# A change to a kernel

A Trainium2 kernel in raw Bass. Each change is traced through the code before it is run; then its result is given, and at the end why.

## The inputs

The reference program's inputs, by name, type and shape:

~~~text
L0_attn_hidden_states: float32 [2, 512, 512]
L0_attn_in_proj_w: float32 [18560, 512]
L0_attn_conv_w: float32 [10240, 1, 4]
L0_attn_conv_b: float32 [10240]
L0_attn_dt_bias: float32 [128]
L0_attn_A_log: float32 [128]
L0_attn_D: float32 [128]
L0_attn_norm_weight: float32 [8192]
L0_attn_out_proj_w: float32 [512, 8192]
L0_ffn_W: float32 [512, 512]
L0_ffn_b: float32 [512]
L0_ffn_A: float32 [64, 512]
L0_ffn_B: float32 [512, 64]
L0_ffn_gate_w: float32 [4, 512]
L0_ffn_gate_b: float32 [4]
~~~

## The kernel

This version passes the check below. Parts that the changes do not touch are left out, as marked.

~~~python
from contextlib import ExitStack
import numpy as np
import concourse.bass as bass
from concourse import mybir
F32 = mybir.dt.float32
F32R = mybir.dt.float32r
ALU = mybir.AluOpType
ACT = mybir.ActivationFunctionType
AXX = mybir.AxisListType.X
P = 128
NB, L, HID = 2, 512, 512
HEADS, HD, STATE, GROUPS, TAPS = 128, 64, 128, 8, 4
INTER = HEADS * HD
GN = GROUPS * STATE
KT = HID // P
NJ = L // P
NS = NJ - 1
STEPS = INTER // P
PER_GROUP = STEPS // GROUPS
EPS = 1e-5
RANKS = (8, 16, 32, 64)
MAXR = RANKS[-1]
NR = len(RANKS)
AG = MAXR + NR
UNITS = 2 * GROUPS + STEPS
LOADS = GROUPS + STEPS
NPAR = 7
SERIES = [1.0 / (2 * k + 1) for k in range(8)]
# ... lines 29 to 31 left out
PRO_DVE_VAR = 2 * NJ + 1
PRO_DVE_XN = PRO_DVE_VAR + NJ
PRO_DVE_XT = PRO_DVE_XN + NJ
PRO_DVE_ABS = PRO_DVE_XT + 2
PRO_DVE_AG = PRO_DVE_ABS + 2
PRO_DVE_SC = PRO_DVE_AG + 4
PRO_DVE_CS = PRO_DVE_SC + 15
PRO_DVE_DTT = PRO_DVE_CS + 1
PRO_DVE_UM = PRO_DVE_DTT + 16
PRO_DVE_DTD = PRO_DVE_UM + 1
PRO_DVE_UT = PRO_DVE_DTD + 1
PRO_DVE = PRO_DVE_UT + NJ
CONST, SCALED = 6, 3
CR = 4
def mixer_kernel(nc, x, w_step, w_bc, w_dt, w_out, par, headpar, w_ffn, w_ag, w_b, b_ffn, b_gate, out):
    with ExitStack() as ctx:
        def sb(name, shape, dt=F32):
            return ctx.enter_context(nc.sbuf_tensor(name, shape, dt))
        def sem(name):
            return ctx.enter_context(nc.semaphore(name))
        cs_dram = nc.dram_tensor("cs_rows", [NB, HEADS, L], F32, kind="Internal").ap()
        ec_dram = nc.dram_tensor("ec_rows", [NB, HEADS, L], F32, kind="Internal").ap()
        ident = sb("ident", [P, P])
        causal = sb("causal", [P, P])
        ones = sb("ones", [P, 1])
        chunked = sb("chunked", [P, L])
        par_sb = sb("par_sb", [P, UNITS, NPAR])
        hp = sb("hp", [P, 2])
        nA = sb("nA", [P, 2])
        w_b_sb = sb("w_b_sb", [MAXR, HID])
        b_row = sb("b_row", [P, HID])
        bg_row = sb("bg_row", [P, NR])
        minus_half = sb("minus_half", [P, NJ])
        xTh = sb("xTh", [P, NB, KT, L], F32R)
        xTl = sb("xTl", [P, NB, KT, L], F32R)
        gt = sb("gt", [P, GROUPS, L])
# ... lines 68 to 87 left out
        S = sb("S", [P, NS, P])
# ... lines 89 to 125 left out
        def bank(name):
            return ctx.enter_context(nc.psum_tensor(name, [P, L], F32))
        bo = [bank(f"bo{j}") for j in range(NJ)]
        bh, bg, bt, by = bank("bh"), bank("bg"), bank("bt"), bank("by")
        bank_b, bank_c = (bh, bt), (bg, by)
        ld_const, const_ok, scaled = sem("ld_const"), sem("const_ok"), sem("scaled")
        ld_x, ld_pw = [sem(f"ld_x{i}") for i in range(NB)], sem("ld_pw")
        ld_raw = [sem(f"ld_raw{i}") for i in range(2)]
        ld_rawo = [sem(f"ld_rawo{i}") for i in range(2)]
        ld_cs = [sem(f"ld_cs{i}") for i in range(2)]
        ld_ec = [sem(f"ld_ec{i}") for i in range(2)]
        st_cs, st_out = sem("st_cs"), sem("st_out")
        pv, pa, pp, pe_ = sem("pro_dve"), sem("pro_act"), sem("pro_pool"), sem("pro_pe")
        a_tap, a_th, a_tg, a_rl, a_ex, a_s1, a_xh, a_sq, a_wh, a_wn, a_woh, a_bt = (sem(n) for n in (
            "a_tap", "a_th", "a_tg", "a_rl", "a_ex", "a_s1", "a_xh", "a_sq", "a_wh", "a_wn", "a_woh", "a_bt"))
        p_wl, p_wol, p_xl, p_sqa, p_rr = (sem(n) for n in ("p_wl", "p_wol", "p_xl", "p_sqa", "p_rr"))
        v_tap, v_h2, v_x, v_xd, v_m, v_s, v_y1, v_off, v_add, v_xg, v_sg, v_g, v_ms, v_acc = (sem(n) for n in (
            "v_tap", "v_h2", "v_x", "v_xd", "v_m", "v_s", "v_y1", "v_off", "v_add", "v_xg", "v_sg", "v_g", "v_ms",
            "v_acc"))
        t_b, t_c, t_gm, t_bt, t_hs, t_g, t_t, t_st, t_d, t_off, t_out, t_ss = (sem(n) for n in (
            "t_b", "t_c", "t_gm", "t_bt", "t_hs", "t_g", "t_t", "t_st", "t_d", "t_off", "t_out", "t_ss"))
        def did(n, per=1, k=None):
            return n * per + (CR + (per if k is None else k))
        def landed(n):
            return 16 * (n // 2 + 1)
        def squares(b, m):
            return CR + (b * STEPS + m + 1) - (b * STEPS + m) // PER_GROUP - 1
        def start(eng, sems):
            for s in sems:
                eng.sem_inc(s, CR)
        def has(m):
            return 0 <= m < STEPS
        def chunk(c):
            return slice(P * c, P * (c + 1))
        block = ctx.enter_context(nc.Block())
        @block.sync
        def _(sp):
            def load_x(b):
                sp.dma_start(acc[:, b], x[b].rearrange("(j p) d -> p j d", p=P)).then_inc(ld_x[b], 16)
            load_x(0)
            sp.dma_start(par_sb[:, :, :], par).then_inc(ld_const, 16)
            sp.dma_start(hp[:, :], headpar).then_inc(ld_const, 16)
            sp.dma_start(w_b_sb[:, :], w_b).then_inc(ld_const, 16)
            sp.dma_start(b_row[:, :], b_ffn.unsqueeze(0).broadcast_to([P, HID])).then_inc(ld_const, 16)
            sp.dma_start(bg_row[:, :], b_gate.unsqueeze(0).broadcast_to([P, NR])).then_inc(ld_const, 16)
            def load_pair(n, src):
                sp.wait_ge(p_wl, did(n - 2))
                sp.dma_start(raw[:, n % 2, :], src).then_inc(ld_raw[n % 2], 16)
            for b in range(NB):
                sp.wait_ge(p_wol, did(b * STEPS - 1))
                sp.dma_start(raw_o[:, 0, :], w_dt).then_inc(ld_pw, 16)
                sp.dma_start(raw_o[:, 1, 0:KT * AG], w_ag).then_inc(ld_pw, 16)
                sp.wait_ge(t_d, did(b * STEPS - 1))
                sp.dma_start(raw_f, w_ffn).then_inc(ld_pw, 16)
                for g in range(GROUPS):
                    load_pair(b * LOADS + g, w_bc[g])
                    if b == 0 and g == 1:
                        load_x(1)
                sp.wait_ge(pv, b * PRO_DVE + PRO_DVE_CS)
                sp.dma_start(cs_dram[b], csT).then_inc(st_cs, 16)
                sp.wait_ge(pa, b * PRO_ACT + ACT_E)
                sp.dma_start(ec_dram[b], ecT).then_inc(st_cs, 16)
                sp.wait_ge(st_cs, b * 32 + 32)
                for m in range(-2, STEPS):
                    n = b * STEPS + m
                    if has(m + 2):
                        load_pair(b * LOADS + GROUPS + m + 2, w_step[m + 2])
                    if has(m):
                        sp.wait_ge(p_wol, did(n - 2))
                        sp.dma_start(raw_o[:, m % 2, :], w_out[m]).then_inc(ld_rawo[m % 2], 16)
                    if has(m + 1):
                        sp.wait_ge(a_ex, did(n - 1))
                        sp.dma_start(cs_row[:, (m + 1) % 2, :, :].rearrange("p h l -> p (h l)"),
                                     cs_dram[b:b + 1, 2 * m + 2:2 * m + 4, :].rearrange("a h l -> a (h l)")
                                     .broadcast_to([P, 2 * L])).then_inc(ld_cs[(m + 1) % 2], 16)
                    if has(m):
                        sp.wait_ge(v_off, did(n - 2))
                        for h in range(2):
                            sp.dma_start(ec_row[HD * h:HD * (h + 1), m % 2, :],
                                         ec_dram[b, 2 * m + h:2 * m + h + 1, P:L].broadcast_to([HD, NS * P])) \
                                .then_inc(ld_ec[m % 2], 16)
                sp.wait_ge(v_acc, did(b * GROUPS + (GROUPS - 1), NJ))
                sp.dma_start(out[b].rearrange("(j p) d -> p j d", p=P), acc[:, b, :, :]).then_inc(st_out, 16)
            sp.wait_ge(st_out, NB * 16)
        @block.scalar
        def _(act):
            start(act, (a_tap, a_th, a_tg, a_rl, a_ex, a_s1, a_xh, a_sq, a_wh, a_wn, a_woh, a_bt))
            act.wait_ge(ld_const, 80)
            act.activation(nA[:, 0:1], hp[:, 1:2], ACT.Exp).then_inc(scaled, 1)
            def split_hi(n):
                act.wait_ge(ld_raw[n % 2], landed(n))
                act.activation(wh[:, n % 2, :], raw[:, n % 2, :], ACT.Copy).then_inc(a_wh, 1)
            def last_tap(un, u, src):
                act.wait_ge(v_h2, did(un - 2))
                act.activation(cv[:, u, :], src[:, :], ACT.Identity, bias=par_sb[:, un % UNITS, TAPS:TAPS + 1],
                               scale=par_sb[:, un % UNITS, TAPS - 1:TAPS]).then_inc(a_tap, 1)
            def tanh_conv(un, u, dst):
                act.wait_ge(v_tap, did(un, 3))
                act.activation(dst[:, :], cv[:, u, :], ACT.Tanh, scale=0.5).then_inc(a_th, 1)
            def rises(b, m, h):
                for j in range(NJ):
                    e = act.activation(mt[:, m % 2, h, chunk(j)], cs_row[:, m % 2, h, chunk(j)], ACT.Relu,
                                       bias=cs_tok[:, b, j, 2 * m + h:2 * m + h + 1], scale=-1.0)
                e.then_inc(a_rl, 1)
            for b in range(NB):
                act.wait_ge(ld_pw, b * 48 + 48)
                act.wait_ge(t_out, did(b * STEPS - 1))
                act.activation(woh[:, 0, :], raw_o[:, 0, :], ACT.Copy).then_inc(pa, 1)
                act.activation(woh[:, 1, 0:KT * AG], raw_o[:, 1, 0:KT * AG], ACT.Copy).then_inc(pa, 1)
                act.activation(whf[b], raw_f, ACT.Copy).then_inc(pa, 1)
                for g in range(2):
                    split_hi(b * LOADS + g)
# ... lines 238 to 241 left out
                act.wait_ge(pv, b * PRO_DVE + PRO_DVE_ABS)
                act.activation(de, dab, ACT.Exp, scale=-1.0).then_inc(pa, 1)
                act.wait_ge(pv, b * PRO_DVE + PRO_DVE_SC)
                act.activation(ex[:, :, :], sc[:, :, :], ACT.Exp).then_inc(pa, 1)
# ... lines 246 to 251 left out
                for g in range(GROUPS + 1):
                    if g < GROUPS:
                        act.wait_ge(t_b, did(b * GROUPS + g))
                        last_tap(b * UNITS + 2 * g, 0, bank_b[g % 2])
                        act.wait_ge(t_c, did(b * GROUPS + g))
                        last_tap(b * UNITS + 2 * g + 1, 1, bank_c[g % 2])
                    if g < GROUPS:
                        split_hi(b * LOADS + g + 2)
                    if g < GROUPS:
                        tanh_conv(b * UNITS + 2 * g, 0, bank_b[g % 2])
                        tanh_conv(b * UNITS + 2 * g + 1, 1, bank_c[g % 2])
                    if g >= 1:
                        act.wait_ge(t_bt, did(b * GROUPS + g - 1))
                        act.activation(btok[:, g - 1], bo[3][:, 0:NS * P].rearrange("p (c k) -> p c k", c=NS),
                                       ACT.Copy).then_inc(a_bt, 1)
                    if g == 4:
                        act.wait_ge(pe_, b * PRO_PE + PE_CS)
                        act.activation(cs_tok[:, b], bo[0][:, :].rearrange("p (j h) -> p j h", j=NJ), ACT.Copy)
                        act.activation(dt_tok[:, b], bo[1][:, :].rearrange("p (j h) -> p j h", j=NJ), ACT.Copy) \
                            .then_inc(pa, 1)
                    if g == 5:
                        act.wait_ge(pe_, b * PRO_PE + PE_TABD)
                        act.activation(dd_tok[:, b], bo[0][:, 0:NS * P].rearrange("p (j h) -> p j h", j=NS), ACT.Copy)
                        act.activation(cd_bc[:, b], bo[1][:, 0:(NS - 1) * P].rearrange("p (j h) -> p j h", j=NS - 1),
                                       ACT.Copy).then_inc(pa, 1)
                for m in range(-2, STEPS + 2):
                    n, un, u = b * STEPS + m, b * UNITS + 2 * GROUPS + m, m % 2
                    if has(m - 2):
                        act.wait_ge(v_xg, did(n - 2))
                        act.wait_ge(t_out, did(n - 4))
                        act.activation(xh[:, u, :], xg[:, u, :], ACT.Copy).then_inc(a_xh, 1)
                        if (m - 2) % PER_GROUP == 0:
                            act.wait_ge(t_ss, did((n - 2) // PER_GROUP - 1))
                            act.activation(sqa[:, :], xg[:, u, :], ACT.Square).then_inc(a_sq, 1)
                        else:
                            act.wait_ge(p_sqa, squares(b, m - 3))
                            act.activation(sq[:, :], xg[:, u, :], ACT.Square).then_inc(a_sq, 1)
                    if has(m):
                        act.wait_ge(ld_cs[u], landed(n))
# ... lines 291 to 294 left out
                    if has(m - 1):
                        act.wait_ge(t_st, did(n - 1))
                        act.wait_ge(t_off, did(n - 2))
                        act.activation(S[:, 0, :], bt[:, 0:P], ACT.Copy).then_inc(a_s1, 1)
                    if has(m):
                        rises(b, m, 1)
                        tanh_conv(un, u, bh)
                        act.wait_ge(a_rl, did(n, 2))
                        act.activation(mt[:, u], mt[:, u], ACT.Exp, scale=-1.0).then_inc(a_ex, 1)
                    if has(m - 1):
                        act.wait_ge(ld_rawo[1 - u], landed(n - 1))
                        act.activation(raw_o[:, 1 - u, :], raw_o[:, 1 - u, :], ACT.Identity,
                                       scale=par_sb[:, 2 * GROUPS + m - 1, 6:7]).then_inc(a_wn, 1)
                    if has(m):
                        act.wait_ge(t_g, did(n))
                        act.wait_ge(v_sg, did(n - 1))
                        act.activation(tg[:, :], bg[:, :], ACT.Tanh, scale=0.5).then_inc(a_tg, 1)
                    if has(m - 1):
                        act.wait_ge(a_wn, did(n - 1))
                        act.wait_ge(t_out, did(n - 3))
                        act.activation(woh[:, 1 - u, :], raw_o[:, 1 - u, :], ACT.Copy).then_inc(a_woh, 1)
                    if m >= 0 and has(m + 2):
                        act.wait_ge(t_g, did(n))
                        split_hi(b * LOADS + GROUPS + m + 2)
        @block.gpsimd
        def _(pool):
            start(pool, (p_wl, p_wol, p_xl, p_sqa, p_rr))
            pool.memset(ident[:, :], 0.0).then_inc(const_ok, 1)
            pool.memset(causal[:, :], 0.25).then_inc(const_ok, 1)
            pool.memset(ones[:, :], 1.0).then_inc(const_ok, 1)
            pool.memset(minus_half[:, :], -0.5).then_inc(const_ok, 1)
            pool.memset(chunked[:, :], 1.0).then_inc(const_ok, 1)
            pool.wait_ge(const_ok, 5)
            pool.affine_select(out=ident[:, :], in_=ident[:, :], compare_op=ALU.not_equal, fill=1.0, base=0,
                               pattern=[[-1, P]], channel_multiplier=1)
            pool.affine_select(out=causal[:, :], in_=causal[:, :], compare_op=ALU.is_ge, fill=0.0, base=0,
                               pattern=[[1, P]], channel_multiplier=-1)
            pool.memset(chunked[:, :].rearrange("p (j c) -> p j c", j=NJ)[:, :, 0:1], 0.0).then_inc(const_ok, 1)
            def scale_consts():
                pool.wait_ge(scaled, 1)
                pool.tensor_scalar(nA[:, 1:2], nA[:, 0:1], -1.0, 1.0, ALU.mult, ALU.mult).then_inc(scaled, 1)
                pool.tensor_scalar(par_sb[:, :, 5:6], par_sb[:, :, 5:6], 0.5, 1.0, ALU.mult, ALU.mult) \
                    .then_inc(scaled, 1)
            def pieces(width):
                return [slice(c, c + 256) for c in range(0, width, 256)]
            def split_lo(n):
                pool.wait_ge(a_wh, did(n))
                for part in pieces(2 * KT * P):
                    e = pool.tensor_tensor(wl[:, n % 2, part], raw[:, n % 2, part], wh[:, n % 2, part].bitcast(F32),
                                           ALU.subtract)
                e.then_inc(p_wl, 1)
            def rms(g):
                pool.wait_ge(v_ms, did(g))
                pool.tensor_tensor(rr[:, :], ms[:, :], minus_half[:, :], ALU.pow).then_inc(p_rr, 1)
            for b in range(NB):
                pool.wait_ge(pv, b * PRO_DVE + PRO_DVE_VAR)
                pool.tensor_tensor(rstd[:, :], ve[:, :], minus_half[:, :], ALU.pow).then_inc(pp, 1)
                if b == 0:
                    pool.wait_ge(ld_const, 80)
                    scale_consts()
                pool.wait_ge(pa, b * PRO_ACT + ACT_FFN)
                pool.tensor_tensor(wol[:, 0, :], raw_o[:, 0, :], woh[:, 0, :].bitcast(F32), ALU.subtract) \
                    .then_inc(pp, 1)
                pool.tensor_tensor(wol[:, 1, 0:KT * AG], raw_o[:, 1, 0:KT * AG],
                                   woh[:, 1, 0:KT * AG].bitcast(F32), ALU.subtract).then_inc(pp, 1)
                pool.tensor_tensor(wlf[b], raw_f, whf[b].bitcast(F32), ALU.subtract).then_inc(pp, 1)
                for g in range(GROUPS):
                    split_lo(b * LOADS + g)
                    if g == 1:
                        pool.wait_ge(pv, b * PRO_DVE + PRO_DVE_XN)
                        for j in range(NJ):
                            e = pool.tensor_tensor(acc[:, b, j, :], acc[:, b, j, :], b_row[:, :], ALU.add)
                        e.then_inc(pp, 1)
                for m in range(-2, STEPS + 2):
                    n, u = b * STEPS + m, m % 2
                    if m - 2 >= PER_GROUP and (m - 2) % PER_GROUP == 0:
                        rms((n - 2) // PER_GROUP - 1)
                    if has(m - 2):
                        pool.wait_ge(a_xh, did(n - 2))
                        for part in pieces(L):
                            e = pool.tensor_tensor(xl[:, u, part], xg[:, u, part], xh[:, u, part].bitcast(F32),
                                                   ALU.subtract)
                        e.then_inc(p_xl, 1)
                        if (m - 2) % PER_GROUP:
                            pool.wait_ge(a_sq, did(n - 2))
                            pool.wait_ge(p_sqa, squares(b, m - 3))
                            for part in pieces(L):
                                e = pool.tensor_tensor(sqa[:, part], sqa[:, part], sq[:, part], ALU.add)
                            e.then_inc(p_sqa, 1)
                    if has(m - 1):
                        pool.wait_ge(a_woh, did(n - 1))
                        for part in pieces(HID):
                            e = pool.tensor_tensor(wol[:, 1 - u, part], raw_o[:, 1 - u, part],
                                                   woh[:, 1 - u, part].bitcast(F32), ALU.subtract)
                        e.then_inc(p_wol, 1)
                    if has(m + 2):
                        split_lo(b * LOADS + GROUPS + m + 2)
                rms(b * GROUPS + (GROUPS - 1))
        @block.tensor
        def _(pe):
            start(pe, (t_b, t_c, t_gm, t_bt, t_hs, t_g, t_t, t_st, t_d, t_off, t_out, t_ss))
            pe.wait_ge(const_ok, CONST)
            def three(dst, lhs, rhs, stop=True):
                pairs = [(lhs[a], rhs[c]) for a, c in ((0, 0), (0, 1), (1, 0))]
                for n, (a, c) in enumerate(pairs):
                    for k in range(KT):
                        mm = pe.matmul(dst, a(k), c(k), start=(n == 0 and k == 0),
                                       stop=(stop and n == 2 and k == KT - 1))
                return mm
            def weights(w, u, kind):
                return lambda k: w[:, u, (kind * KT + k) * P:(kind * KT + k + 1) * P]
            def tokens(t, b, j=None):
                return lambda k: t[:, b, k, :] if j is None else t[:, b, k, chunk(j)]
            def project(dst, b, u, kind):
                return three(dst[:, :], (weights(wh, u, kind), weights(wl, u, kind)), (tokens(xTh, b), tokens(xTl, b)))
            for b in range(NB):
                pe.wait_ge(v_acc, did(b * GROUPS - 1, NJ))
                pe.wait_ge(pv, b * PRO_DVE + PRO_DVE_XN)
                for j in range(NJ):
# ... lines 414 to 417 left out
                pe.wait_ge(pp, b * PRO_POOL + POOL_DT)
                pe.wait_ge(v_sg, did(b * STEPS - 1))
                three(bg[:, :], tuple((lambda k, w=w: w[:, 0, chunk(k)]) for w in (woh, wol)),
                      (tokens(xTh, b), tokens(xTl, b))).then_inc(pe_, 1)
                pe.wait_ge(pp, b * PRO_POOL + POOL_AG)
                pe.wait_ge(v_h2, did(b * UNITS - 1))
                for j in range(NJ):
                    mm = three(bh[:, AG * j:AG * (j + 1)], (tokens(xTh, b, j), tokens(xTl, b, j)),
# ... lines 426 to 432 left out
                for g in range(GROUPS + 1):
                    if g < GROUPS:
                        pe.wait_ge(p_wl, did(b * LOADS + g))
                        if g == 0:
                            pe.wait_ge(pv, b * PRO_DVE + PRO_DVE_AG)
                        elif g == 1:
                            pe.wait_ge(v_off, did(b * STEPS - 1))
                        else:
                            pe.wait_ge(v_h2, did(b * UNITS + 2 * g - 4))
                        project(bank_b[g % 2], b, g % 2, 0).then_inc(t_b, 1)
                        if g == 1:
                            pe.wait_ge(pv, b * PRO_DVE + PRO_DVE_UT)
                        elif g >= 2:
                            pe.wait_ge(v_h2, did(b * UNITS + 2 * g - 3))
                        project(bank_c[g % 2], b, g % 2, 1).then_inc(t_c, 1)
                    if g == 0:
                        pe.wait_ge(pv, b * PRO_DVE + PRO_DVE_UM)
                        pe.wait_ge(v_ms, did(b * GROUPS - 1))
                        for j in range(NJ):
                            mm = pe.transpose(by[0:MAXR, chunk(j)], um[:, j, :], ident[:, :])
# ... lines 453 to 462 left out
                    if g == 5:
                        pe.wait_ge(pa, b * PRO_ACT + ACT_TAB)
                        for c in range(NS):
                            pe.transpose(bo[0][:, chunk(c)], dtd[:, chunk(c)], ident[:, :])
                        for c in range(1, NS):
                            mm = pe.matmul(bo[1][:, chunk(c - 1)],
                                           ecT[:, P * c + P - 1:P * c + P].broadcast_to([P, P]),
                                           ident[:, :], start=True, stop=True)
                        mm.then_inc(pe_, 1)
                    if g >= 1:
                        n, u = b * GROUPS + g - 1, (g - 1) % 2
                        if g == 1:
                            pe.wait_ge(pv, b * PRO_DVE + PRO_DVE)
                        pe.wait_ge(v_h2, did(b * UNITS + 2 * g - 1))
                        pe.wait_ge(v_g, did(n - 1))
                        for j in range(NJ):
                            mm = pe.matmul(bo[2][:, chunk(j)], h2[:, u, chunk(j)], ct[:, g - 1, chunk(j)],
                                           start=True, stop=True)
                        mm.then_inc(t_gm, 1)
                        pe.wait_ge(a_bt, did(n - 1))
                        for c in range(NS):
                            mm = pe.transpose(bo[3][:, chunk(c)], h2[:, u, chunk(c)], ident[:, :])
                        mm.then_inc(t_bt, 1)
                for m in range(STEPS + 2):
                    n, un, u = b * STEPS + m, b * UNITS + 2 * GROUPS + m, m % 2
                    if has(m):
                        pe.wait_ge(p_wl, did(b * LOADS + GROUPS + m))
                        pe.wait_ge(v_h2, did(un - 1 if m else un - 4))
                        project(bh, b, u, 0).then_inc(t_hs, 1)
                    if has(m - 1):
                        g = (m - 1) % GROUPS
                        pe.wait_ge(v_xd, did(n - 1))
                        pe.wait_ge(v_x, did(n - 1))
                        if m == 1:
                            pe.wait_ge(a_bt, did(b * GROUPS + (GROUPS - 1)))
                        for c in range(NS):
                            mm = pe.matmul(bt[:, chunk(c)], btok[:, g, c, :], xd[:, c, :], start=True, stop=True)
                        mm.then_inc(t_st, 1)
                        pe.wait_ge(v_m, did(n - 1))
                        pe.wait_ge(v_xg, did(n - 2))
                        if m - 1 >= PER_GROUP and (m - 3) % PER_GROUP == PER_GROUP - 1:
                            pe.wait_ge(v_ms, did((n - 3) // PER_GROUP))
                        for j in range(NJ):
                            for h in range(2):
# ... lines 507 to 509 left out
                    if has(m):
                        pe.wait_ge(v_sg, did(n - 1))
                        if m == 0:
                            pe.wait_ge(v_h2, did(un - 3))
                        project(bg, b, u, 1).then_inc(t_g, 1)
                    if has(m - 1):
                        pe.wait_ge(v_s, did(n - 1, 4))
                        for c in range(NS):
                            mm = pe.matmul(bt[:, chunk(c)], S[:, c, :], ct[:, g, chunk(c + 1)], start=True, stop=True)
                        mm.then_inc(t_off, 1)
                    if has(m - 2):
                        first = (m - 2) % PER_GROUP == 0
                        pe.wait_ge(p_xl, did(n - 2))
                        pe.wait_ge(p_wol, did(n - 2))
                        if m == 2:
                            pe.wait_ge(a_bt, did(b * GROUPS + (GROUPS - 1)))
                            pe.wait_ge(v_g, did(b * GROUPS + (GROUPS - 1)))
                        for j in range(NJ):
                            if first and m > 2:
                                pe.wait_ge(v_acc, did((n - 2) // PER_GROUP - 1, NJ, j + 1))
                            for k, (a, c) in enumerate(((xh, woh), (xh, wol), (xl, woh))):
                                mm = pe.matmul(bo[j][:, :], a[:, u, chunk(j)], c[:, u, :], start=(first and k == 0),
                                               stop=False, skip_group_check=True)
                        mm.then_inc(t_out, 1)
                    if has(m):
                        pe.wait_ge(v_h2, did(un))
                        pe.wait_ge(v_off, did(n - 1))
                        for j in range(NJ):
                            mm = pe.transpose(bt[:, chunk(j)], h2[:, u, chunk(j)], ident[:, :])
                        mm.then_inc(t_t, 1)
                    if has(m - 2) and (m - 2) % PER_GROUP == PER_GROUP - 1:
                        pe.wait_ge(p_sqa, squares(b, m - 2))
                        pe.wait_ge(v_xg, did(min(n - 1, b * STEPS + STEPS - 1)))
                        for j in range(NJ):
                            mm = pe.matmul(by[:, j:j + 1], sqa[:, chunk(j)], ones[:, 0:1], start=True, stop=True)
                        mm.then_inc(t_ss, 1)
        @block.vector
        def _(dve):
            start(dve, (v_tap, v_h2, v_x, v_xd, v_m, v_s, v_y1, v_off, v_add, v_xg, v_sg, v_g, v_ms, v_acc))
            def tap(un, u, src, k):
                if k == 1:
                    dve.wait_ge(a_tap, did(un))
                else:
                    dve.wait_ge(v_tap, did(un, 3, k - 1))
                dve.scalar_tensor_tensor(out=cv[:, u, k:], in0=src[:, 0:L - k],
                                         scalar=par_sb[:, un % UNITS, TAPS - 1 - k:TAPS - k], in1=cv[:, u, k:],
                                         op0=ALU.mult, op1=ALU.add).then_inc(v_tap, 1)
            def silu_conv(un, u, src, dst):
                dve.wait_ge(a_th, did(un))
                dve.scalar_tensor_tensor(out=dst, in0=src[:, :], scalar=1.0, in1=cv[:, u, :],
                                         op0=ALU.add, op1=ALU.mult).then_inc(v_h2, 1)
            def mean_square(g):
                dve.wait_ge(t_ss, did(g))
                dve.tensor_scalar(ms[:, :], by[:, 0:NJ], 1.0 / (INTER // GROUPS), 4 * EPS, ALU.mult, ALU.add) \
                    .then_inc(v_ms, 1)
            def add_group(b, g):
                dve.wait_ge(p_rr, did(g))
                dve.wait_ge(t_out, did(g * PER_GROUP + (PER_GROUP - 1)))
                for j in range(NJ):
                    dve.scalar_tensor_tensor(out=acc[:, b, j, :], in0=bo[j][:, :], scalar=rr[:, j:j + 1],
                                             in1=acc[:, b, j, :], op0=ALU.mult, op1=ALU.add).then_inc(v_acc, 1)
            def next_state(b, i, c):
                for h in range(2):
                    cols = slice(HD * h, HD * (h + 1))
                    dve.scalar_tensor_tensor(out=S[:, c, cols], in0=S[:, c - 1, cols],
                                             scalar=cd_bc[:, b, c - 1, 2 * i + h:2 * i + h + 1],
                                             in1=bt[:, P * c + HD * h:P * c + HD * (h + 1)],
                                             op0=ALU.mult, op1=ALU.add).then_inc(v_s, 1)
            def prologue(b):
                done = [0]
                def tick(ins):
                    done[0] += 1
                    ins.then_inc(pv, 1)
                def link(ins):
                    tick(ins)
                    dve.wait_ge(pv, b * PRO_DVE + done[0])
# ... lines 586 to 594 left out
                dve.wait_ge(pp, b * PRO_POOL + POOL_RSTD)
                dve.wait_ge(v_m, did(b * STEPS - 1))
                for j in range(NJ):
                    link(dve.tensor_scalar(xn[:, j, :], acc[:, b, j, :], mv[:, j, 0:1], rstd[:, j:j + 1],
# ... lines 599 to 604 left out
                assert done[0] == PRO_DVE_XT
                dve.wait_ge(const_ok, CONST)
                dve.wait_ge(scaled, SCALED)
                dve.wait_ge(pe_, b * PRO_PE + PE_DT)
                dve.wait_ge(a_ex, did(b * STEPS - 1))
                dve.wait_ge(a_sq, did(b * STEPS - 1))
                dve.wait_ge(p_xl, did(b * STEPS - 1))
                dve.wait_ge(t_ss, did(b * GROUPS - 1))
                link(dve.tensor_scalar(dv, bg[:, :], hp[:, 0:1], None, ALU.add))
# ... lines 614 to 667 left out
            for b in range(NB):
                prologue(b)
                for g in range(GROUPS + 1):
                    un = b * UNITS + 2 * g
                    if g < GROUPS:
                        for k in range(1, TAPS):
                            tap(un, 0, bank_b[g % 2], k)
                        for k in range(1, TAPS):
                            tap(un + 1, 1, bank_c[g % 2], k)
                    if g == 1:
                        dve.wait_ge(pe_, b * PRO_PE + PE_LORA)
                        dve.wait_ge(pp, b * PRO_POOL + POOL_ACC)
                        for j in range(NJ):
                            dve.tensor_tensor(acc[:, b, j, :], bo[j][:, :], acc[:, b, j, :], ALU.add).then_inc(pv, 1)
                    if g < GROUPS:
                        silu_conv(un, 0, bank_b[g % 2], h2[:, g % 2, :])
                        silu_conv(un + 1, 1, bank_c[g % 2], ct[:, g, :])
                    if g >= 1:
                        dve.wait_ge(t_gm, did(b * GROUPS + g - 1))
                        dve.tensor_tensor(gt[:, g - 1, :].rearrange("p (j c) -> p j c", j=NJ),
                                          bo[2][:, :].rearrange("p (j c) -> p j c", j=NJ),
                                          causal[:, :].unsqueeze(1).broadcast_to([P, NJ, P]), ALU.mult) \
                            .then_inc(v_g, 1)
                for m in range(STEPS + 2):
                    n, un, u = b * STEPS + m, b * UNITS + 2 * GROUPS + m, m % 2
                    ended = (n - 2) // PER_GROUP - 1 if m - 2 >= PER_GROUP and (m - 2) % PER_GROUP == 0 else None
                    if ended is not None:
                        mean_square(ended)
                    heads = slice(2 * m - 2, 2 * m)
                    if has(m - 1):
                        dve.wait_ge(t_t, did(n - 1))
                        dve.wait_ge(t_st, did(n - 2))
                        if m == 1:
                            dve.wait_ge(pa, b * PRO_ACT + ACT_TABD)
                        dve.tensor_tensor(xd[:, :, :].rearrange("p j (h c) -> p j h c", h=2),
                                          bt[:, 0:NS * P].rearrange("p (j h c) -> p j h c", j=NS, h=2),
                                          dd_tok[:, b, :, heads].unsqueeze(3).broadcast_to([P, NS, 2, HD]),
                                          ALU.mult).then_inc(v_xd, 1)
                        dve.wait_ge(t_d, did(n - 2))
                        dve.tensor_tensor(xt[:, :, :].rearrange("p j (h c) -> p j h c", h=2),
                                          bt[:, :].rearrange("p (j h c) -> p j h c", j=NJ, h=2),
                                          dt_tok[:, b, :, heads].unsqueeze(3).broadcast_to([P, NJ, 2, HD]),
                                          ALU.mult).then_inc(v_x, 1)
                    if has(m):
                        tap(un, u, bh, 1)
                    if has(m - 1):
                        dve.wait_ge(a_s1, did(n - 1))
                        next_state(b, m - 1, 1)
                    if has(m):
                        tap(un, u, bh, 2)
                        tap(un, u, bh, 3)
                    if has(m - 1):
                        dve.wait_ge(v_s, did(n - 1, 4, 2))
                        next_state(b, m - 1, 2)
                        dve.wait_ge(t_d, did(n - 1))
                        dve.scalar_tensor_tensor(out=by[:, :], in0=h2[:, 1 - u, :],
                                                 scalar=par_sb[:, 2 * GROUPS + m - 1, 5:6], in1=by[:, :],
                                                 op0=ALU.mult, op1=ALU.add).then_inc(v_y1, 1)
                    if ended is not None:
                        add_group(b, ended)
                    if has(m):
                        dve.wait_ge(t_t, did(n - 2))
                        silu_conv(un, u, bh, h2[:, u, :])
                        dve.wait_ge(a_tg, did(n))
                        dve.scalar_tensor_tensor(out=sg[:, u, :], in0=tg[:, :], scalar=1.0, in1=bg[:, :],
                                                 op0=ALU.add, op1=ALU.mult).then_inc(v_sg, 1)
                    if has(m - 1):
                        dve.wait_ge(t_off, did(n - 1))
                        dve.wait_ge(ld_ec[1 - u], 2 * landed(n - 1))
                        dve.tensor_tensor(yo[:, :], bt[:, 0:NS * P], ec_row[:, 1 - u, :], ALU.mult).then_inc(v_off, 1)
                        dve.wait_ge(v_off, did(n - 1))
                        dve.wait_ge(v_y1, did(n - 1))
                        dve.tensor_tensor(by[:, P:], by[:, P:], yo[:, :], ALU.add).then_inc(v_add, 1)
                        dve.wait_ge(v_add, did(n - 1))
                        dve.wait_ge(p_xl, did(n - 3))
                        dve.wait_ge(a_sq, did(n - 3))
                        dve.tensor_tensor(xg[:, 1 - u, :], by[:, :], sg[:, 1 - u, :], ALU.mult).then_inc(v_xg, 1)
                    if has(m):
                        dve.wait_ge(a_ex, did(n))
                        dve.wait_ge(v_g, did(b * GROUPS + min(m, GROUPS - 1)))
                        dve.tensor_tensor(mt[:, u], mt[:, u],
                                          gt[:, m % GROUPS, :].unsqueeze(1).broadcast_to([P, 2, L]),
                                          ALU.mult).then_inc(v_m, 1)
                mean_square(b * GROUPS + (GROUPS - 1))
                add_group(b, b * GROUPS + (GROUPS - 1))
_HEADS = [h for i in range(STEPS) for h in (16 * (i // 8) + i % 8, 16 * (i // 8) + i % 8 + 8)]
_INS = ["x", "w_step", "w_bc", "w_dt", "w_out", "par", "headpar", "w_ffn", "w_ag", "w_b", "b_ffn", "b_gate"]
def kernel(**inputs):
    import concourse.bacc as bacc
    from concourse.bass_utils import run_bass_kernel_spmd as run
    np_ = {k.split("_", 1)[1]: np.asarray(v) for k, v in inputs.items()}
    at = {k: np_[k] for k in np_}
# ... lines 760 to 762 left out
    def by_d(rows):
        return rows.reshape(-1, P, KT, P).transpose(0, 3, 2, 1)
# ... lines 765 to 786 left out
    for name in _INS:
        a = np.ascontiguousarray(given[name])
        arrays[f"in_{name}"] = a
        args.append(nc.dram_tensor(f"in_{name}", a.shape, F32, kind="ExternalInput").ap())
    out = nc.dram_tensor("out_dram", (NB, L, HID), F32, kind="ExternalOutput").ap()
# ... lines 792 to 795 left out
~~~

## The check

Each version is built for the chip and then run in the instruction-level simulator with its race detector on. The run must end, and the outputs must be finite and agree with the reference within bounds. A version can fail by a data race, a semaphore race, a deadlock, NaN or inf, wrong values, a read of memory that it has not written, or a refusal by the build. The simulator fills memory that was never written with NaN and refuses most reads of bytes that still belong to an earlier tile.

## Change 1, to the kernel above

~~~diff
--- before.py
+++ after.py
@@ -41,7 +41,7 @@
 PRO_DVE_DTD = PRO_DVE_UM + 1
 PRO_DVE_UT = PRO_DVE_DTD + 1
 PRO_DVE = PRO_DVE_UT + NJ
-CONST, SCALED = 6, 3
+CONST, SCALED = 5, 3
 CR = 4
 def mixer_kernel(nc, x, w_step, w_bc, w_dt, w_out, par, headpar, w_ffn, w_ag, w_b, b_ffn, b_gate, out):
     with ExitStack() as ctx:
@@ -52,7 +52,6 @@
         cs_dram = nc.dram_tensor("cs_rows", [NB, HEADS, L], F32, kind="Internal").ap()
         ec_dram = nc.dram_tensor("ec_rows", [NB, HEADS, L], F32, kind="Internal").ap()
         ident = sb("ident", [P, P])
-        causal = sb("causal", [P, P])
         ones = sb("ones", [P, 1])
         chunked = sb("chunked", [P, L])
         par_sb = sb("par_sb", [P, UNITS, NPAR])
@@ -138,9 +137,10 @@
         pv, pa, pp, pe_ = sem("pro_dve"), sem("pro_act"), sem("pro_pool"), sem("pro_pe")
         a_tap, a_th, a_tg, a_rl, a_ex, a_s1, a_xh, a_sq, a_wh, a_wn, a_woh, a_bt = (sem(n) for n in (
             "a_tap", "a_th", "a_tg", "a_rl", "a_ex", "a_s1", "a_xh", "a_sq", "a_wh", "a_wn", "a_woh", "a_bt"))
-        p_wl, p_wol, p_xl, p_sqa, p_rr = (sem(n) for n in ("p_wl", "p_wol", "p_xl", "p_sqa", "p_rr"))
-        v_tap, v_h2, v_x, v_xd, v_m, v_s, v_y1, v_off, v_add, v_xg, v_sg, v_g, v_ms, v_acc = (sem(n) for n in (
-            "v_tap", "v_h2", "v_x", "v_xd", "v_m", "v_s", "v_y1", "v_off", "v_add", "v_xg", "v_sg", "v_g", "v_ms",
+        a_g = sem("a_g")
+        p_g, p_wl, p_wol, p_xl, p_sqa, p_rr = (sem(n) for n in ("p_g", "p_wl", "p_wol", "p_xl", "p_sqa", "p_rr"))
+        v_tap, v_h2, v_x, v_xd, v_m, v_s, v_y1, v_off, v_add, v_xg, v_sg, v_ms, v_acc = (sem(n) for n in (
+            "v_tap", "v_h2", "v_x", "v_xd", "v_m", "v_s", "v_y1", "v_off", "v_add", "v_xg", "v_sg", "v_ms",
             "v_acc"))
         t_b, t_c, t_gm, t_bt, t_hs, t_g, t_t, t_st, t_d, t_off, t_out, t_ss = (sem(n) for n in (
             "t_b", "t_c", "t_gm", "t_bt", "t_hs", "t_g", "t_t", "t_st", "t_d", "t_off", "t_out", "t_ss"))
@@ -209,7 +209,7 @@
             sp.wait_ge(st_out, NB * 16)
         @block.scalar
         def _(act):
-            start(act, (a_tap, a_th, a_tg, a_rl, a_ex, a_s1, a_xh, a_sq, a_wh, a_wn, a_woh, a_bt))
+            start(act, (a_g, a_tap, a_th, a_tg, a_rl, a_ex, a_s1, a_xh, a_sq, a_wh, a_wn, a_woh, a_bt))
             act.wait_ge(ld_const, 80)
             act.activation(nA[:, 0:1], hp[:, 1:2], ACT.Exp).then_inc(scaled, 1)
             def split_hi(n):
@@ -261,6 +261,8 @@
                         tanh_conv(b * UNITS + 2 * g, 0, bank_b[g % 2])
                         tanh_conv(b * UNITS + 2 * g + 1, 1, bank_c[g % 2])
                     if g >= 1:
+                        act.wait_ge(t_gm, did(b * GROUPS + g - 1))
+                        act.activation(gt[:, g - 1, :], bo[2][:, :], ACT.Copy, scale=0.25).then_inc(a_g, 1)
                         act.wait_ge(t_bt, did(b * GROUPS + g - 1))
                         act.activation(btok[:, g - 1], bo[3][:, 0:NS * P].rearrange("p (c k) -> p c k", c=NS),
                                        ACT.Copy).then_inc(a_bt, 1)
@@ -318,17 +320,14 @@
                         split_hi(b * LOADS + GROUPS + m + 2)
         @block.gpsimd
         def _(pool):
-            start(pool, (p_wl, p_wol, p_xl, p_sqa, p_rr))
+            start(pool, (p_g, p_wl, p_wol, p_xl, p_sqa, p_rr))
             pool.memset(ident[:, :], 0.0).then_inc(const_ok, 1)
-            pool.memset(causal[:, :], 0.25).then_inc(const_ok, 1)
             pool.memset(ones[:, :], 1.0).then_inc(const_ok, 1)
             pool.memset(minus_half[:, :], -0.5).then_inc(const_ok, 1)
             pool.memset(chunked[:, :], 1.0).then_inc(const_ok, 1)
-            pool.wait_ge(const_ok, 5)
+            pool.wait_ge(const_ok, 4)
             pool.affine_select(out=ident[:, :], in_=ident[:, :], compare_op=ALU.not_equal, fill=1.0, base=0,
                                pattern=[[-1, P]], channel_multiplier=1)
-            pool.affine_select(out=causal[:, :], in_=causal[:, :], compare_op=ALU.is_ge, fill=0.0, base=0,
-                               pattern=[[1, P]], channel_multiplier=-1)
             pool.memset(chunked[:, :].rearrange("p (j c) -> p j c", j=NJ)[:, :, 0:1], 0.0).then_inc(const_ok, 1)
             def scale_consts():
                 pool.wait_ge(scaled, 1)
@@ -358,8 +357,14 @@
                 pool.tensor_tensor(wol[:, 1, 0:KT * AG], raw_o[:, 1, 0:KT * AG],
                                    woh[:, 1, 0:KT * AG].bitcast(F32), ALU.subtract).then_inc(pp, 1)
                 pool.tensor_tensor(wlf[b], raw_f, whf[b].bitcast(F32), ALU.subtract).then_inc(pp, 1)
-                for g in range(GROUPS):
-                    split_lo(b * LOADS + g)
+                for g in range(GROUPS + 2):
+                    if g < GROUPS:
+                        split_lo(b * LOADS + g)
+                    if g >= 2:
+                        pool.wait_ge(a_g, did(b * GROUPS + g - 2))
+                        scores = gt[:, g - 2, :].rearrange("p (j c) -> p j c", j=NJ)
+                        pool.affine_select(out=scores, in_=scores, compare_op=ALU.is_ge, fill=0.0, base=0,
+                                           pattern=[[0, NJ], [1, P]], channel_multiplier=-1).then_inc(p_g, 1)
                     if g == 1:
                         pool.wait_ge(pv, b * PRO_DVE + PRO_DVE_XN)
                         for j in range(NJ):
@@ -474,7 +479,7 @@
                         if g == 1:
                             pe.wait_ge(pv, b * PRO_DVE + PRO_DVE)
                         pe.wait_ge(v_h2, did(b * UNITS + 2 * g - 1))
-                        pe.wait_ge(v_g, did(n - 1))
+                        pe.wait_ge(a_g, did(n - 1))
                         for j in range(NJ):
                             mm = pe.matmul(bo[2][:, chunk(j)], h2[:, u, chunk(j)], ct[:, g - 1, chunk(j)],
                                            start=True, stop=True)
@@ -523,7 +528,7 @@
                         pe.wait_ge(p_wol, did(n - 2))
                         if m == 2:
                             pe.wait_ge(a_bt, did(b * GROUPS + (GROUPS - 1)))
-                            pe.wait_ge(v_g, did(b * GROUPS + (GROUPS - 1)))
+                            pe.wait_ge(a_g, did(b * GROUPS + (GROUPS - 1)))
                         for j in range(NJ):
                             if first and m > 2:
                                 pe.wait_ge(v_acc, did((n - 2) // PER_GROUP - 1, NJ, j + 1))
@@ -545,7 +550,7 @@
                         mm.then_inc(t_ss, 1)
         @block.vector
         def _(dve):
-            start(dve, (v_tap, v_h2, v_x, v_xd, v_m, v_s, v_y1, v_off, v_add, v_xg, v_sg, v_g, v_ms, v_acc))
+            start(dve, (v_tap, v_h2, v_x, v_xd, v_m, v_s, v_y1, v_off, v_add, v_xg, v_sg, v_ms, v_acc))
             def tap(un, u, src, k):
                 if k == 1:
                     dve.wait_ge(a_tap, did(un))
@@ -682,12 +687,6 @@
                     if g < GROUPS:
                         silu_conv(un, 0, bank_b[g % 2], h2[:, g % 2, :])
                         silu_conv(un + 1, 1, bank_c[g % 2], ct[:, g, :])
-                    if g >= 1:
-                        dve.wait_ge(t_gm, did(b * GROUPS + g - 1))
-                        dve.tensor_tensor(gt[:, g - 1, :].rearrange("p (j c) -> p j c", j=NJ),
-                                          bo[2][:, :].rearrange("p (j c) -> p j c", j=NJ),
-                                          causal[:, :].unsqueeze(1).broadcast_to([P, NJ, P]), ALU.mult) \
-                            .then_inc(v_g, 1)
                 for m in range(STEPS + 2):
                     n, un, u = b * STEPS + m, b * UNITS + 2 * GROUPS + m, m % 2
                     ended = (n - 2) // PER_GROUP - 1 if m - 2 >= PER_GROUP and (m - 2) % PER_GROUP == 0 else None
@@ -744,7 +743,7 @@
                         dve.tensor_tensor(xg[:, 1 - u, :], by[:, :], sg[:, 1 - u, :], ALU.mult).then_inc(v_xg, 1)
                     if has(m):
                         dve.wait_ge(a_ex, did(n))
-                        dve.wait_ge(v_g, did(b * GROUPS + min(m, GROUPS - 1)))
+                        dve.wait_ge(p_g, did(b * GROUPS + min(m, GROUPS - 1)))
                         dve.tensor_tensor(mt[:, u], mt[:, u],
                                           gt[:, m % GROUPS, :].unsqueeze(1).broadcast_to([P, 2, L]),
                                           ALU.mult).then_inc(v_m, 1)
~~~

### Trace

1. Diff in order.
 - `CONST` goes from 6 to 5.
 - Buffer `causal` is dropped.
 - Semaphores `a_g` and `p_g` are added and `v_g` is dropped. The `start` lists follow.
 - ACT, blocks `g >= 1`: waits `t_gm`, copies `bo[2]` times 0.25 into `gt[:, g-1]`, increments `a_g`.
 - Pool constants: four memsets, wait 4, one `affine_select` fewer.
 - Pool group loop: `GROUPS + 2` trips. For `g >= 2` it waits `a_g`, then does an in-place `affine_select` on `gt[:, g-2]` and increments `p_g`.
 - PE: two waits move from `v_g` to `a_g`.
 - DVE: the multiply into `gt` and its `t_gm` wait go. The `mt` multiply waits `p_g`.

2. Constants. Four memsets give `const_ok` 4, `pool.wait_ge(const_ok, 4)` needs all of them, and the last `chunked` memset brings 5. `CONST` 5 is reached only by that last increment. It follows the `ident` select on the in-order Pool queue, and both touch each core's own partitions. The printed lines leave no reader of `causal`.

3. Semaphore arithmetic. `did(n)` is n + 5, and `start` adds 4. For n = 0, `pe.wait_ge(a_g, did(-1))` needs 4, met by the start alone. Group 0 then needs 5, group 7 needs 12, batch 1 group 7 needs 20. ACT increments `a_g` once per group, 8 per batch, so it ends at 20. Pool increments `p_g` for g = 2..9, groups 0..7, also 8 per batch. Each semaphore has one incrementing engine, so no other increment can meet its wait.

4. Values. Old: `bo[2]` times `causal`, with 0.25 where c - p >= 0 and 0 elsewhere. New: ACT Copy with `scale=0.25`, then keep where 0·j + c - p >= 0, fill 0. `pattern=[[0, NJ], [1, P]]` matches the view `[P, 4, 128]` and restarts c at every chunk, as the old broadcast did. The Trainium skill's ScalarE page gives func(scale·in + bias). The skill's ScalarE activation tables page says Copy gets its own operand handling in the back end without saying what that is. A plain immediate scale remains a small risk.

5. Engine legality. ACT reads PSUM and writes fp32 SBUF. Pool touches only `gt`, in SBUF, never `bo[2]`. Each Pool core reads and writes its own 16 partitions in place, so cores do not depend on each other. The input of each select is guarded by `a_g` for that group: Pool g = 2 needs 5, g = 9 needs 12.

6. Bank `bo[2]`. PE writes group n after `a_g` of n - 1, and ACT reads after `t_gm` of n. At g = 1 PE also waits `pv` for `PRO_DVE`, whose last NJ ticks are the DVE adds reading `bo[0..3]`. So DVE is out of the bank before PE writes group 0. At m = 2 PE waits `a_g` of group 7 before the output sums enter `bo[2]`. No two engines meet there.

7. Removed wait: did DVE's `t_gm` also protect `h2`? `silu_conv` at g + 1 writes `h2[:, (g+1) % 2]`, the half that PE reads for group g - 1 in both the score matmuls and the `bo[3]` transposes. Take g = 1: DVE at trip 2 overwrites `h2[:, 0]`, read by PE trip 1. DVE first waits `a_th` for unit 4. ACT issues that tanh in trip 2, after its trip 1 waits `t_gm` of 0 and `t_bt` of 0. `t_bt` comes from the last reader of that half. The chain PE, ACT, DVE replaces the removed wait. For the last: `silu_conv` at m = 0 writes `h2[:, 0]` after the tanh of unit 16, issued after ACT trip 8 waited `t_bt` of 7. At m = 1, `h2[:, 1]` was last read by group 7, covered by the same wait.

8. `gt` across batches. Previously DVE both wrote and read it. Now ACT in batch 1 trip 1 overwrites `gt[:, 0]`, which DVE read in the `mt` multiplies of batch 0, the last such read at m = 56 (56 % 8 = 0). ACT waits `t_gm` of n = 8, and PE waited there on `pv` for 2·`PRO_DVE`. Those ticks come after the prologue's `dve.wait_ge(v_m, did(b * STEPS - 1))`, that is, after all `v_m` of batch 0. Slices 1 to 7 are written later still. The old Pool selects also precede, since DVE waited `p_g` before those multiplies.

9. `gt` read in the batch. DVE at m waits `p_g` for `min(m, 7)` and reads `gt[:, m % 8]`. m = 0 needs 5 with slice 0; m = 7 needs 12 with slice 7; m = 8 reads slice 0 with 12 already reached. Each slice has been both copied and masked.

10. Could the Pool waits close a cycle? Pool g = 2 emits `split_lo(2)` first, then waits `a_g` of 0. That needs ACT trip 1, PE trip 1 (`p_wl` of 1) and `pv` at `PRO_DVE`. The latter needs `POOL_ACC`, issued at Pool g = 1. In the middle, Pool g = 5 waits `a_g` of 3, from ACT trip 4, which needs PE trip 4 and `p_wl` of 4, already given. ACT trip 4 issues `split_hi(6)` before its copy; that needs `ld_raw`, hence `p_wl` of 4, given too.

11. The tail: ACT trip 7 runs `split_hi(9)`, whose load waits `p_wl` of 7. Pool gives that at g = 7, having first met `a_g` of 4 at g = 6, from ACT trip 5. Pool g = 8 and 9 need ACT trips 7 and 8, for which PE needs no `p_wl` beyond 7. Only then does Pool issue `split_lo(8)`, and PE m = 0 wants it after PE trip 8. No cycle appears.

12. PE waits changed from `v_g`. Old `v_g` of n - 1 told PE that DVE had finished `silu_conv` of group n; `pe.wait_ge(v_h2, did(b * UNITS + 2 * g - 1))` says that by itself. At m = 2, `bo[0]` and `bo[1]` were last read by ACT at trips 4 and 5, before `a_g` of 7, so the new wait still covers them.

13. ACT neighbours. The new copy stands between the tanh calls and the `btok` copy; it touches neither `cv` nor `btok`. Buffer views defined in lines 89 to 125 are left out, so aliasing with `gt` cannot be checked. DVE prologue scratch would in any case finish before `pv` at `PRO_DVE`.

14. Weighing. No fault is found. The riskiest new accesses are the ACT overwrite of `gt` in batch 1, closed by the `v_m` wait and the full `pv` wait on PE, and the `h2` reuse, closed by `act.wait_ge(t_bt, ...)` ahead of the next tanh. What remains is Copy with a scale, the zero-step pattern and unseen aliasing. The forecast is a pass.

Verdict before the run: it passes the check (chance of passing: 88 in 100).

### Result

The version passed the check. It also gave the right result on a Trainium2 chip.

## Why change 1 passed

A near version deadlocked:

~~~text
DeadlockException: Deadlock detected!
simulate(): machine quiescent with 31 timeline(s) still parked — deadlock:
  core 0 I-1333: parked on SemWait { wait: SyncWait { sync_type: semaphore, id: 154, ant_name: Some("t_gm"), wait_mode: sem_ge_imm, wait_value: Some(5), wait_reg: None }, receive_overhead_ns: 8 }
  core 0 I-17953: parked on SemWait { wait: SyncWait { sync_type: semaphore, id: 118, ant_name: Some("pro_pool"), wait_mode: sem_ge_imm, wait_value: Some(5), wait_reg: None }, receive_overhead_ns: 7 }
[cut]
~~~

From that version to this one:

~~~diff
--- before.py
+++ after.py
@@ -358,10 +358,10 @@
                                    woh[:, 1, 0:KT * AG].bitcast(F32), ALU.subtract).then_inc(pp, 1)
                 pool.tensor_tensor(wlf[b], raw_f, whf[b].bitcast(F32), ALU.subtract).then_inc(pp, 1)
-                for g in range(GROUPS + 1):
+                for g in range(GROUPS + 2):
                     if g < GROUPS:
                         split_lo(b * LOADS + g)
-                    if g >= 1:
-                        pool.wait_ge(a_g, did(b * GROUPS + g - 1))
-                        scores = gt[:, g - 1, :].rearrange("p (j c) -> p j c", j=NJ)
+                    if g >= 2:
+                        pool.wait_ge(a_g, did(b * GROUPS + g - 2))
+                        scores = gt[:, g - 2, :].rearrange("p (j c) -> p j c", j=NJ)
                         pool.affine_select(out=scores, in_=scores, compare_op=ALU.is_ge, fill=0.0, base=0,
                                            pattern=[[0, NJ], [1, P]], channel_multiplier=-1).then_inc(p_g, 1)
~~~

The place most easily broken is Pool's in-order stream at `g == 1`. There Pool issues the `acc` add whose `e.then_inc(pp, 1)` is its fifth `pp` tick, after `rstd`, two `wol` and `wlf`. DVE's `dve.wait_ge(pp, b * PRO_POOL + POOL_ACC)` needs it before the `acc` adds that end the prologue count. PE's `pe.wait_ge(pv, b * PRO_DVE + PRO_DVE)` stands before the first score matmul, whose `t_gm` releases ACT's copy and `a_g`. So group 0's `a_g` depends on Pool's add.

The version keeps this acyclic with `if g >= 2:` and `a_g` index `g - 2`: Pool waits for no `a_g` until the trip after the add. The near version had `if g >= 1:` with `g - 1`, above the add. Pool at `g = 1` waited for `a_g` 5 while still owing `pp` 5. The message fits: I-1333 is parked on `t_gm` 5, likely ACT's wait for group 0, and I-17953 on `pro_pool` 5, likely DVE's wait. Pool's own wait is not among the lines shown; it would be in the part cut.

The deciding rule comes from the code: a wait must not precede, on its engine's in-order stream, an increment on which that wait depends. The two-trip lag leaves split loads free, since `split_lo` of each trip precedes its select.

The trace in hindsight. The forecast was right. Step 10 decided it: it traced Pool `g = 2` through ACT and PE trip 1 to `pv` at `PRO_DVE`, and closed with "issued at Pool g = 1", the increment that the near version's wait blocked. Step 11 closed the tail. 

The passing run and the chip settle step 4's doubts: Copy with `scale=0.25` and the pattern `[[0, NJ], [1, P]]` gave the right values. Step 13 rested on left-out buffer lines; the right result shows no harm from aliasing there. Step 10 used `POOL_ACC`, whose value is left out, though five printed `pp` increments in batch 0 match the message's 5.

To carry over. When work moved to another engine adds a wait to that engine's in-order stream, list the increments that still follow the wait there and check that the awaited result needs none of them, above all in the first trips, where one-time prologue work is interleaved with the loop.
